# A change to a kernel

A Trainium2 kernel in raw Bass. Each change is traced through the code before it is run; then its result is given, and at the end why.

## The inputs

From the reference program:

~~~python
kernel_name = 'mk_gnn_resnorm_d2_gnn_r8_6b0fd6'
~~~

The reference program's inputs, by name, type and shape:

~~~text
x: float32 [6250, 256]
src: int32 [106250]
dst: int32 [106250]
edge_type_500: int32 [106250]
edge_weight: float32 [106250]
L1_gnn_relation_emb: float32 [500, 256]
L1_gnn_msg_w: float32 [4, 64, 64]
L1_gnn_msg_b: float32 [4, 64]
L1_gnn_upd_w: float32 [4, 64, 64]
L1_gnn_upd_b: float32 [4, 64]
L1_gnn_gate_w: float32 [1, 256]
L1_gnn_gate_b: float32 [1]
~~~

## The kernel

This version passes the check below. Parts that the changes do not touch are left out, as marked.

~~~python
from contextlib import ExitStack
import concourse.bass as bass
from concourse import mybir
ALU = mybir.AluOpType
ACT = mybir.ActivationFunctionType
F32 = mybir.dt.float32
BF16 = mybir.dt.bfloat16
I32 = mybir.dt.int32
AX_X = mybir.AxisListType.X
ds = bass.ds
P = 128
UNROLL = 4
COPIES = UNROLL
def build_gnn(nc, x, src, dst, edge_type, edge_weight, rel, msg_w, msg_b, upd_w, upd_b, gate_w, gate_b, out):
    N, C = x.shape
    H = C // 2
    E = src.shape[0]
    R = rel.shape[0]
    NB = -(-N // P)
    NBX = NB + 1
    LAST = N - (NB - 1) * P
    ER = max(d for d in range(1, P + 1) if E % d == 0)
    EC = E // ER
    T = -(-((E + NB * (P - 1)) // P) // (2 * UNROLL)) * 2 * UNROLL
    G = T // UNROLL
    PAIRS = G // 2
    RT = max(d for d in range(1, P + 1) if R % d == 0)
    RK = R // RT
    W0 = H + 2
    W1 = C + 2
    ROWS = -(-(N + P) // P) * P
    EPS = 1e-5
    B4 = 4
    CB = C // B4
    NCUM = NBX + 3
    FB = 5
    assert EC % FB == 0 and C == 2 * P
    rec_dram = nc.dram_tensor("edge_records", [E + P, 4], F32).ap()
    sum_dram = [nc.dram_tensor(f"source_sums_{k}", [ROWS, W0], F32).ap() for k in range(COPIES)]
    h_dram = nc.dram_tensor("scaled_nodes", [NB * P, W1], F32).ap()
    r_dram = nc.dram_tensor("gated_relations", [R, W1], F32).ap()
    x_halves = x.rearrange("n (h c) -> (n h) c", h=2)
    with ExitStack() as ctx:
        def sb(name, shape, dt):
            return ctx.enter_context(nc.sbuf_tensor(name, shape, dt))
        def sem(name):
            return ctx.enter_context(nc.semaphore(name))
        bank = [ctx.enter_context(nc.psum_tensor(f"bank{k}", [P, 512], F32)) for k in range(8)]
        nodes = sb("nodes", [P, NBX * C], F32)
# ... lines 50 to 53 left out
        tile_block = sb("tile_block", [1, T], I32)
# ... lines 55 to 97 left out
        ring = sb("ring", [P, 2 * UNROLL * W1 * 2], F32)
        hg = [ring[:, q * UNROLL * W1:(q + 1) * UNROLL * W1] for q in range(2)]
        rg = [ring[:, (2 + q) * UNROLL * W1:(3 + q) * UNROLL * W1] for q in range(2)]
        xg = [ring[:, q * UNROLL * H:(q + 1) * UNROLL * H] for q in range(2)]
        combined = [ring[:, (2 * H + q * W0) * UNROLL:(2 * H + (q + 1) * W0) * UNROLL] for q in range(2)]
        same = ring[:, 2 * (H + W0) * UNROLL:(3 * H + 2 * W0) * UNROLL]
        same_earlier = ring[:, (3 * H + 2 * W0) * UNROLL:(4 * H + 2 * W0) * UNROLL]
        spread_sb = ring[:, (4 * H + 2 * W0) * UNROLL:(5 * H + 2 * W0) * UNROLL]
# ... lines 106 to 114 left out
        gather_idx = [sb(f"gather_idx{q}", [P, UNROLL], I32) for q in range(2)]
        type_idx = [sb(f"type_idx{q}", [P, UNROLL], I32) for q in range(2)]
        scatter_idx = [sb(f"scatter_idx{q}", [P, UNROLL], I32) for q in range(2)]
        product = [sb(f"product{q}", [P, UNROLL * W1], F32) for q in range(2)]
        assert RK <= UNROLL
        rel_sb, rel_out = product[0][:, 0:RK * C], product[1][:, 0:RK * W1]
        sums4 = [ring[:, q * COPIES * W0:(q + 1) * COPIES * W0] for q in range(2)]
        sums = sb("sums", [P, W0], F32)
        y_node = [sb(f"y_node{q}", [P, C], F32) for q in range(2)]
        deg_dst = sb("deg_dst", [P, NB], F32)
# ... lines 125 to 168 left out
        idx_ready = sem("idx_ready")
        x_gathered = [sem(f"x_gathered{q}") for q in range(2)]
        local_ready = sem("local_ready")
        onehot_ready = sem("onehot_ready")
        onehot_w_ready = sem("onehot_w_ready")
        not_neg_ready = sem("not_neg_ready")
        valid_ready = sem("valid_ready")
        src_rel_ready = sem("src_rel_ready")
        key_ready = sem("key_ready")
        keys_spread = sem("keys_spread")
        same_ready = sem("same_ready")
        same_earlier_ready = sem("same_earlier_ready")
        n_earlier_ready = sem("n_earlier_ready")
        degree_ready = sem("degree_ready")
        first_ready = sem("first_ready")
        scatter_idx_ready = sem("scatter_idx_ready")
        spread_done = sem("spread_done")
        spread_copied = sem("spread_copied")
        summed = sem("summed")
        acc0_added = sem("acc0_added")
        combined_done = sem("combined_done")
        combined_copied = sem("combined_copied")
        added = sem("added")
        sums_in = [sem(f"sums_in{q}") for q in range(2)]
        block_summed = sem("block_summed")
        deg_src_ready = sem("deg_src_ready")
        rdeg_ready = sem("rdeg_ready")
        y_ready = sem("y_ready")
        stats_ready = sem("stats_ready")
        var_ready = sem("var_ready")
        eps_added = sem("eps_added")
        roots_ready = sem("roots_ready")
        rroots_ready = sem("rroots_ready")
        x1_ready = sem("x1_ready")
        deg_dst_ready = sem("deg_dst_ready")
        root_dst_ready = sem("root_dst_ready")
        dst_scale_ready = sem("dst_scale_ready")
        h_built = sem("h_built")
        h_stored = [sem(f"h_stored{q}") for q in range(2)]
        acc1_zero = sem("acc1_zero")
        idx1_ready = sem("idx1_ready")
        rows_gathered = [sem(f"rows_gathered{q}") for q in range(2)]
        local1_ready = sem("local1_ready")
        onehot1_ready = sem("onehot1_ready")
# ... lines 213 to 230 left out
        out_stored = [sem(f"out_stored{q}") for q in range(2)]
        def tiles(ap, n):
            return ap.rearrange("p (s c) -> p s c", s=n)
        block = ctx.enter_context(nc.Block())
        @block.sync
        def _(sp):
            def as_rows(a):
                return a.rearrange("(p c) -> p c", p=ER)
            sp.dma_start(dst_i, as_rows(dst)).then_inc(edges_in, 16)
            sp.dma_start(src_i, as_rows(src)).then_inc(edges_in, 16)
            sp.dma_start(wgt_f, as_rows(edge_weight)).then_inc(edges_in, 16)
            sp.dma_start(typ_i, as_rows(edge_type)).then_inc(edges_in, 16)
            sp.dma_start(next_dst[0:ER - 1, :], as_rows(dst)[1:ER, 0:1], allow_slow_non_contiguous=True).then_inc(edges_in, 16)
            sp.dma_start(tiles(nodes[:, 0:(NB - 1) * C], NB - 1),
                         x[0:(NB - 1) * P, :].rearrange("(b p) c -> p b c", p=P)).then_inc(x_in, 16)
            sp.wait_ge(tail_zero, 1)
            sp.dma_start(nodes[0:LAST, (NB - 1) * C:NB * C], x[(NB - 1) * P:N, :]).then_inc(x_tail_in, 16)
            sp.wait_ge(acc0_zero, 1)
            for k in range(COPIES):
                sp.dma_start(sum_dram[k].rearrange("(p r) c -> p (r c)", p=P),
                             acc0[:, 0:ROWS // P * W0]).then_inc(zeroed, 16)
            sp.wait_ge(tables_ready, 1)
            sp.wait_ge(rec_ready, 1)
            with sp.Fori(0, PAIRS) as i:
                for s in range(2 * UNROLL):
                    off = sp.value_load(tile_offset[0:1, ds(i * (2 * UNROLL) + s, 1)], min_val=0, max_val=E)
                    sp.dma_start(records[:, ds(i * (8 * UNROLL) + 4 * s, 4)],
                                 rec_dram[ds(off, P), :]).then_inc(rec_in, 16)
                sp.wait_ge(rec_in, i * (32 * UNROLL) + 32 * UNROLL)
                sp.sem_inc(wait_holder, 1)
            sp.wait_ge(added, G * UNROLL * 16)
            def load_sums(b, q):
                for k in range(COPIES):
                    sp.dma_start(sums4[q][:, k * W0:(k + 1) * W0], sum_dram[k][ds(b * P, P), :]).then_inc(sums_in[q], 16)
            def store_h(b, q, n):
                sp.wait_ge(h_built, n + 2)
                sp.dma_start(h_dram[ds(b * P, P), :], h_rows[q]).then_inc(h_stored[q], 16)
            load_sums(0, 0)
            load_sums(1, 1)
            with sp.Fori(0, (NB - 1) // 2 - 1) as i:
                for q in range(2):
                    sp.wait_ge(block_summed, i * 2 + (q + 1))
                    load_sums(i * 2 + (q + 2), q)
                    store_h(i * 2 + q, q, i * 2 + (q + 1))
            sp.wait_ge(block_summed, NB - 2)
            load_sums(NB - 1, 0)
            store_h(NB - 3, 0, NB - 2)
            store_h(NB - 2, 1, NB - 1)
            store_h(NB - 1, 0, NB)
            def store_out(b, q, n, rows=P):
                sp.wait_ge(out_built, n)
                sp.dma_start(out[ds(b * P, rows), :], y_out[q][0:rows, :]).then_inc(out_stored[q], 16)
            with sp.Fori(0, (NB - 1) // 2) as i:
                for q in range(2):
                    store_out(i * 2 + q, q, i * 2 + (q + 1))
            store_out(NB - 1, 0, NB, LAST)
            sp.wait_ge(out_stored[0], 16 * ((NB + 1) // 2))
            sp.wait_ge(out_stored[1], 16 * (NB // 2))
        @block.gpsimd
        def _(pool):
# ... lines 291 to 298 left out
            pool.iota(iota_t, pattern=[[1, T]], base=0, channel_multiplier=0,
                      allow_small_or_imprecise_dtypes=True).then_inc(const_iota, 1)
            pool.memset(nodes[:, (NB - 1) * C:NBX * C], 0.0).then_inc(tail_zero, 1)
            pool.memset(pad_rec[:, 0:1], float(2 * NBX * P)).then_inc(const_iota, 1)
            pool.memset(pad_rec[:, 1:4], 0.0).then_inc(const_iota, 1)
# ... lines 304 to 307 left out
                           tiles(rel_out[0:RT, :], RK)).then_inc(rel_stored, 16)
            pool.wait_ge(rec_built, 4)
            pool.wait_ge(disorder_set, 1)
            unsorted = pool.value_load(disorder[0:1, 0:1], min_val=0, max_val=2 * E)
            with pool.If(unsorted < 1):
                pool.dma_start(rec_dram[0:E, :].rearrange("(p c) f -> p (c f)", p=ER), rec4).then_inc(rec_stored, 16)
                pool.wait_ge(rec_stored, 16)
            with pool.Else():
                pool.wait_ge(pos_ready, 1)
                with pool.Fori(0, EC // FB) as j:
                    pool.tensor_copy(fb_idx[0:ER, :], pos_i[:, ds(j * FB, FB)]).then_inc(fb_copied, 1)
                    pool.tensor_copy(fb_rec[0:ER, :], rec4[:, ds(j * (4 * FB), 4 * FB)]).then_inc(fb_copied, 1)
                    pool.wait_ge(fb_copied, j * 2 + 2)
                    pool.sem_inc(wait_holder, 1)
                    for s in range(FB):
                        pool.indirect_dma_start(rec_dram[0:E, :], bass.IndirectOffsetOnAxis(ap=fb_idx[0:ER, s:s + 1], axis=0),
                                                fb_rec[0:ER, 4 * s:4 * s + 4], None).then_inc(rec_stored, 16)
                    pool.wait_ge(rec_stored, j * (16 * FB) + 16 * FB)
                    pool.sem_inc(wait_holder, 1)
            pool.wait_ge(pad_stored, 16)
            pool.sem_inc(rec_ready, 1)
            def gathers(n, q):
                pool.wait_ge(idx_ready, n)
                pool.wait_ge(summed, n)
                pool.sem_inc(wait_holder, 1)
                for s in range(UNROLL):
                    pool.indirect_dma_start(xg[q][:, s * H:(s + 1) * H], None, x_halves,
                                            bass.IndirectOffsetOnAxis(ap=gather_idx[q][:, s:s + 1], axis=0)
                                            ).then_inc(x_gathered[q], 16)
            def scatters(n, q, first=False):
                pool.wait_ge(scatter_idx_ready, n)
                pool.wait_ge(degree_ready, n)
                pool.wait_ge(combined_copied, n)
                if not first:
                    pool.wait_ge(added, (n - 1) * (16 * UNROLL))
                pool.sem_inc(wait_holder, 1)
                for s in range(UNROLL):
                    pool.indirect_dma_start(sum_dram[s], bass.IndirectOffsetOnAxis(ap=scatter_idx[q][:, s:s + 1], axis=0),
                                            combined[q][:, s * W0:(s + 1) * W0], None,
                                            compute_op=ALU.add).then_inc(added, 16)
            gathers(1, 0)
            pool.wait_ge(zeroed, 16 * COPIES)
            gathers(2, 1)
            scatters(1, 0, first=True)
            with pool.Fori(1, PAIRS) as i:
                gathers(i * 2 + 1, 0)
                scatters(i * 2, 1)
                gathers(i * 2 + 2, 1)
                scatters(i * 2 + 1, 0)
            scatters(G, 1)
            pool.wait_ge(rel_stored, 16)
            pool.wait_ge(h_stored[0], 16 * ((NB + 1) // 2))
            pool.wait_ge(h_stored[1], 16 * (NB // 2))
            with pool.Fori(0, PAIRS) as i:
                for q in range(2):
                    n = i * 2 + (q + 1)
                    pool.wait_ge(idx1_ready, n)
                    pool.wait_ge(product_ready, n)
                    pool.sem_inc(wait_holder, 1)
                    for s in range(UNROLL):
                        pool.indirect_dma_start(hg[q][:, s * W1:(s + 1) * W1], None, h_dram,
                                                bass.IndirectOffsetOnAxis(ap=gather_idx[q][:, s:s + 1], axis=0)
                                                ).then_inc(rows_gathered[q], 16)
                        pool.indirect_dma_start(rg[q][:, s * W1:(s + 1) * W1], None, r_dram,
                                                bass.IndirectOffsetOnAxis(ap=type_idx[q][:, s:s + 1], axis=0)
                                                ).then_inc(rows_gathered[q], 16)
            def add_bias(b, q, n):
                pool.wait_ge(bias_added, n)
                pool.sem_inc(wait_holder, 1)
                pool.tensor_tensor(x_bias[q], nodes[:, ds(b * C, C)], upd_bias[:, :], ALU.add).then_inc(x_bias_ready, 1)
            pool.wait_ge(product_ready, G + 2)
            with pool.Fori(0, (NB - 1) // 2) as i:
# ... lines 380 to 383 left out
        def _(act):
            def blocks(w):
                return [[w[0], w[1], w[2], w[3]], [w[1], w[0], w[3], w[2]],
                        [w[2], w[3], w[0], w[1]], [w[3], w[2], w[1], w[0]]]
# ... lines 388 to 408 left out
            for k in range(2):
                act.wait_ge(prep_pe, 3 + k)
                act.copy(both_t[:, k * C:(k + 1) * C], bank[6 + k][:, 0:C]).then_inc(fold_ready, 1)
            act.wait_ge(prep_pe, 5)
            act.copy(msg_bias[:, :], bank[5][:, 0:C]).then_inc(fold_ready, 1)
            act.wait_ge(gate_lin, RK + 1)
            act.activation(gate[0:RT, :], gate_z[0:RT, :], ACT.Sigmoid, bias=gate_bb[0:RT, :]).then_inc(gate_ready, 1)
            def rec_col(i, q, f):
                return records[:, ds(i * (8 * UNROLL) + 4 * UNROLL * q, 4 * UNROLL)].rearrange(
                    "p (s f) -> p s f", f=4)[:, :, f]
            def indices(i, q, peel):
                act.wait_ge(rec_in, i * (32 * UNROLL) + 32 * UNROLL)
                if not peel:
                    act.wait_ge(x_gathered[q], i * (16 * UNROLL))
                act.activation(gather_idx[q][:, :], rec_col(i, q, 1), ACT.Copy, scale=2.0, bias=1.0).then_inc(idx_ready, 1)
            def copies(i, q, peel):
                n = i * 2 + (q + 1)
                act.wait_ge(spread_done, n)
                act.copy(spread_sb, bank[2][:, :]).then_inc(spread_copied, 1)
                act.wait_ge(combined_done, n)
                if not peel:
                    act.wait_ge(added, (n - 2) * (16 * UNROLL))
                act.copy(tiles(combined[q], UNROLL)[:, :, 0:H], tiles(bank[3][:, :], UNROLL)).then_inc(combined_copied, 1)
            indices(0, 0, True)
            indices(0, 1, True)
            copies(0, 0, True)
            indices(1, 0, False)
            copies(0, 1, True)
            with act.Fori(1, PAIRS - 1) as i:
                indices(i, 1, False)
                copies(i, 0, False)
                indices(i + 1, 0, False)
                copies(i, 1, False)
            indices(PAIRS - 1, 1, False)
            copies(PAIRS - 1, 0, False)
            copies(PAIRS - 1, 1, False)
            act.sem_inc(h_built, 2)
            act.wait_ge(rel_stored, 16)
            act.wait_ge(deg_dst_ready, 1)
            act.activation(root_dst[:, :], deg_dst[:, :], ACT.Sqrt).then_inc(root_dst_ready, 1)
            def node_roots(q, n):
                act.wait_ge(eps_added, n)
                act.activation(roots[q][:, :], under_root[q][:, :], ACT.Sqrt).then_inc(roots_ready, 1)
            def scaled_rows(b, q, n, i):
                act.wait_ge(x1_ready, n)
                if i is not None:
                    act.wait_ge(h_stored[q], i * 16)
                act.mul(h_rows[q][:, 0:C], nodes[:, ds(b * C, C)], rroots[q][:, 0:1])
                act.copy(h_rows[q][:, C:C + 2], rroots[q][:, :]).then_inc(h_built, 1)
            node_roots(0, 1)
            node_roots(1, 2)
            scaled_rows(0, 0, 1, None)
            node_roots(0, 3)
            scaled_rows(1, 1, 2, None)
            with act.Fori(1, (NB - 1) // 2) as i:
                for q in range(2):
# ... lines 465 to 467 left out
            def indices1(i, q, peel):
                if not peel:
                    act.wait_ge(rows_gathered[q], i * (32 * UNROLL))
                act.copy(gather_idx[q][:, :], rec_col(i, q, 1))
                act.copy(type_idx[q][:, :], rec_col(i, q, 3)).then_inc(idx1_ready, 1)
            for q in range(2):
                indices1(0, q, True)
            with act.Fori(1, PAIRS) as i:
                for q in range(2):
                    indices1(i, q, False)
            def stage(b, q):
                act.copy(staged[q][:, 0:C], nodes[:, ds(b * C, C)])
                act.copy(staged[q][:, C:2 * C], acc1[:, ds(b * W1, C)]).then_inc(staged_ready, 1)
            def copy_turned(q, n):
                act.wait_ge(turned_done, n)
                act.copy(turned[q][:, :], bank[q][:, :]).then_inc(turned_copied, 1)
            def root(q, n):
                act.wait_ge(eps1_added, n)
                act.activation(roots[q][:, 1:2], under_root[q][:, 1:2], ACT.Sqrt).then_inc(std_ready, 1)
# ... lines 487 to 502 left out
        def _(dve):
            count = [0]
            def link(ins):
                count[0] += 1
                ins.then_inc(prep, 1)
                dve.wait_ge(prep, count[0])
# ... lines 509 to 511 left out
            dve.wait_ge(const_iota, 7)
            dve.tensor_scalar(ident[:, :], iota_free[:, :], iota_part[:, :], None, ALU.is_equal).then_inc(const_done, 1)
            dve.tensor_scalar(earlier[:, :], iota_free[:, :], iota_part[:, :], None, ALU.is_lt).then_inc(const_done, 1)
            dve.tensor_scalar(later[:, :], iota_free[:, :], iota_part[:, :], None, ALU.is_gt).then_inc(const_done, 1)
            dve.wait_ge(edges_in, 80)
            rec_fields = rec4.rearrange("p (c f) -> p f c", f=4)
# ... lines 518 to 556 left out
            TH = T // 2
# ... lines 558 to 563 left out
            link(dve.tensor_scalar(tile_offset[:, :], off_f, float(E), None, ALU.min))
            dve.tensor_scalar(tile_block[:, :], tile_base[0:1, :], 1.0 / P, None, ALU.mult).then_inc(tables_ready, 1)
            dve.wait_ge(weights_in, 16 * (2 * B4 * B4 + 5))
            link(dve.memset(rel_out[0:RT, :], 0.0))
# ... lines 568 to 571 left out
            dve.wait_ge(gate_lin, RK)
            dve.tensor_reduce(gate_z[0:RT, :], tiles(rel_out[0:RT, :], RK), AX_X, ALU.add).then_inc(gate_lin, 1)
            dve.wait_ge(gate_ready, 1)
            for k in range(RK):
                link(dve.tensor_scalar(rel_out[0:RT, k * W1:k * W1 + C], rel_sb[0:RT, k * C:(k + 1) * C],
                                       gate[0:RT, k:k + 1], None, ALU.mult))
            dve.tensor_copy(tiles(rel_out[0:RT, :], RK)[:, :, C:C + 1].rearrange("p k a -> p (k a)"),
                            gate[0:RT, :]).then_inc(rel_ready, 1)
            link(dve.tensor_copy(upd_bias[:, :].rearrange("p (c b) -> p b c", b=B4),
                                 bias_raw[:, :].rearrange("p (b c) -> p b c", b=B4)))
            unsorted = dve.value_load(disorder[0:1, 0:1], min_val=0, max_val=2 * E)
            with dve.If(unsorted > 0):
                dve.wait_ge(prep_pe, 9)
# ... lines 585 to 587 left out
                with dve.Fori(0, NB) as b:
                    base = b * 5 + (NB + 2)
                    dve.tensor_scalar(work_b, dst_f, limits[0:ER, ds(b, 1)], None, ALU.is_ge).then_inc(counted, 1)
                    dve.wait_ge(counted, base + 1)
                    dve.scalar_tensor_tensor(out=work_b, in0=dst_f, scalar=limits[0:ER, ds(b + 1, 1)], in1=work_b,
                                             op0=ALU.is_lt, op1=ALU.mult).then_inc(counted, 1)
                    dve.wait_ge(counted, base + 2)
                    dve.tensor_tensor_scan(work_c, ones[0:ER, 0:1].broadcast_to([ER, EC]), work_b,
                                           first_pos[0:ER, ds(b, 1)], ALU.mult, ALU.add).then_inc(counted, 1)
                    dve.wait_ge(counted, base + 3)
                    dve.tensor_tensor(work_c, work_c, work_b, ALU.mult).then_inc(counted, 1)
                    dve.wait_ge(counted, base + 4)
                    dve.tensor_tensor(pos, pos, work_c, ALU.add).then_inc(counted, 1)
                    dve.wait_ge(counted, base + 5)
                dve.tensor_copy(pos_i, pos).then_inc(pos_ready, 1)
            for q in range(2):
                link(dve.memset(combined[q], 0.0))
            dve.wait_ge(zeroed, 16 * COPIES)
            dve.wait_ge(x_in, 16)
            dve.wait_ge(x_tail_in, 16)
            def field(i, q, f):
                return records[:, ds(i * (8 * UNROLL) + 4 * UNROLL * q, 4 * UNROLL)].rearrange(
                    "p (s f) -> p s f", f=4)[:, :, f]
            def bcast(ap):
                return ap.unsqueeze(2).broadcast_to([P, UNROLL, P])
            def every(ap):
                return ap.unsqueeze(1).broadcast_to([P, UNROLL, P])
            def keys(i, q):
                n = i * 2 + (q + 1)
# ... lines 617 to 620 left out
                dve.wait_ge(local_ready, n)
                dve.tensor_scalar(not_neg[:, :], local[q][:, :], 0.0, None, ALU.is_ge).then_inc(not_neg_ready, 1)
                dve.wait_ge(not_neg_ready, n)
                dve.scalar_tensor_tensor(out=valid[:, :], in0=local[q][:, :], scalar=float(P), in1=not_neg[:, :],
                                         op0=ALU.is_lt, op1=ALU.mult).then_inc(valid_ready, 1)
                dve.wait_ge(valid_ready, n)
                dve.scalar_tensor_tensor(out=src_rel[q][:, :], in0=field(i, q, 1), scalar=spare[:, :], in1=valid[:, :],
                                         op0=ALU.subtract, op1=ALU.mult).then_inc(src_rel_ready, 1)
                dve.wait_ge(src_rel_ready, n)
                dve.tensor_scalar(src_key[q][:, :], src_rel[q][:, :], spare[:, :], None, ALU.add).then_inc(key_ready, 1)
                dve.wait_ge(summed, n)
                dve.tensor_tensor(tiles(onehot[q][:, :], UNROLL), every(iota_free[:, :]), bcast(local[q][:, :]),
                                  ALU.is_equal).then_inc(onehot_ready, 1)
                dve.wait_ge(onehot_ready, n)
                dve.tensor_tensor(tiles(onehot_w[q][:, :], UNROLL), tiles(onehot[q][:, :], UNROLL),
                                  bcast(field(i, q, 2)), ALU.mult).then_inc(onehot_w_ready, 1)
            def equal_sources(q, n):
                dve.wait_ge(keys_spread, n)
                dve.tensor_tensor(tiles(same, UNROLL), tiles(bank[q][:, :], UNROLL), bcast(src_key[q][:, :]),
                                  ALU.is_equal).then_inc(same_ready, 1)
            def first_of_equal(q, n, peel):
                dve.wait_ge(same_ready, n)
                dve.tensor_tensor(tiles(same_earlier, UNROLL), tiles(same, UNROLL), every(earlier[:, :]),
                                  ALU.mult).then_inc(same_earlier_ready, 1)
                if not peel:
                    dve.wait_ge(added, (n - 2) * (16 * UNROLL))
                dve.tensor_reduce(tiles(combined[q], UNROLL)[:, :, H], tiles(same, UNROLL), AX_X,
                                  ALU.add).then_inc(degree_ready, 1)
                dve.wait_ge(same_earlier_ready, n)
                dve.tensor_reduce(n_earlier[:, :], tiles(same_earlier, UNROLL), AX_X, ALU.add).then_inc(n_earlier_ready, 1)
                dve.wait_ge(n_earlier_ready, n)
                dve.scalar_tensor_tensor(out=first_rel[:, :], in0=n_earlier[:, :], scalar=0.0, in1=src_rel[q][:, :],
                                         op0=ALU.is_equal, op1=ALU.mult).then_inc(first_ready, 1)
                dve.wait_ge(first_ready, n)
                dve.tensor_scalar(scatter_idx[q][:, :], first_rel[:, :], spare[:, :], None,
                                  ALU.add).then_inc(scatter_idx_ready, 1)
            def add_sums(i, q, n):
                dve.wait_ge(summed, n + 2)
                for s in range(UNROLL):
                    b = dve.value_load(tile_block[0:1, ds(i * (2 * UNROLL) + (q * UNROLL + s), 1)], min_val=0, max_val=NB)
                    here = acc0[:, ds(b * W0, H + 1)]
                    dve.wait_ge(acc0_added, n * UNROLL + s)
                    dve.tensor_tensor(here, here, bank[4 + s // 2][:, (s % 2) * C:(s % 2) * C + H + 1],
                                      ALU.add).then_inc(acc0_added, 1)
            def edges0(i, peel=False, last=False):
                for q in range(2):
                    n = i * 2 + (q + 1)
                    equal_sources(q, n)
                    if q == 0:
                        keys(i, 1)
                    elif not last:
                        keys(i + 1, 0)
                    first_of_equal(q, n, peel)
                    add_sums(i, q, n)
            dve.sem_inc(acc0_added, UNROLL)
            keys(0, 0)
            edges0(0, peel=True)
# ... lines 678 to 681 left out
            dve.wait_ge(acc0_added, UNROLL * (G + 1))
            dve.tensor_scalar(deg_dst[:, :], acc0[:, 0:NB * W0].rearrange("p (b w) -> p b w", w=W0)[:, :, H], 1.0, None,
                              ALU.max).then_inc(deg_dst_ready, 1)
            dve.wait_ge(deg_dst_ready, 1)
# ... lines 686 to 689 left out
            def mean_and_var(q, n, y_sem, stats_sem, var_sem, eps_sem):
                dve.bn_stats(stats[:, :], y_node[q][:, :]).then_inc(stats_sem, 1)
                dve.wait_ge(stats_sem, n)
                dve.sem_inc(wait_holder, 1)
                dve.bn_aggr(mean_var[q][:, :], stats[:, :]).then_inc(var_sem, 1)
                dve.wait_ge(var_sem, n)
                dve.tensor_scalar(under_root[q][:, 1:2], mean_var[q][:, 1:2], EPS, None, ALU.add).then_inc(eps_sem, 1)
            def residual0(b, q, n, i):
                dve.wait_ge(sums_in[q], i * (16 * COPIES) + 16 * COPIES)
                dve.tensor_reduce(sums[:, :], sums4[q].rearrange("p (k c) -> p c k", k=COPIES), AX_X,
                                  ALU.add).then_inc(block_summed, 1)
                dve.wait_ge(block_summed, n)
                dve.tensor_scalar(under_root[q][:, 0:1], sums[:, H:H + 1], 1.0, None, ALU.max).then_inc(deg_src_ready, 1)
                dve.scalar_tensor_tensor(out=y_node[q][:, H:C], in0=acc0[:, ds(b * W0, H)], scalar=rdeg_dst[:, ds(b, 1)],
                                         in1=nodes[:, ds(b * C + H, H)], op0=ALU.mult, op1=ALU.add).then_inc(y_ready, 1)
                dve.wait_ge(deg_src_ready, n)
                dve.reciprocal(rdeg_src[:, :], under_root[q][:, 0:1]).then_inc(rdeg_ready, 1)
                dve.wait_ge(rdeg_ready, n)
                dve.scalar_tensor_tensor(out=y_node[q][:, 0:H], in0=sums[:, 0:H], scalar=rdeg_src[:, 0:1],
                                         in1=nodes[:, ds(b * C, H)], op0=ALU.mult, op1=ALU.add).then_inc(y_ready, 1)
                dve.wait_ge(y_ready, n * 2)
                mean_and_var(q, n, y_ready, stats_ready, var_ready, eps_added)
            def normalise0(b, q, n):
                dve.wait_ge(roots_ready, n)
                dve.wait_ge(h_built, n)
                dve.reciprocal(rroots[q][:, :], roots[q][:, :]).then_inc(rroots_ready, 1)
                dve.wait_ge(rroots_ready, n)
                dve.tensor_scalar(nodes[:, ds(b * C, C)], y_node[q][:, :], mean_var[q][:, 0:1], rroots[q][:, 1:2],
                                  ALU.subtract, ALU.mult).then_inc(x1_ready, 1)
            residual0(0, 0, 1, 0)
# ... lines 720 to 726 left out
            def onehots(i, q):
                n = i * 2 + (q + 1)
                dve.tensor_tensor(local[q][:, :], field(i, q, 0),
                                  tile_base[:, ds(i * (2 * UNROLL) + q * UNROLL, UNROLL)],
                                  ALU.subtract).then_inc(local1_ready, 1)
                dve.wait_ge(local1_ready, n)
                dve.wait_ge(summed1, n)
                dve.tensor_tensor(tiles(onehot_w[q][:, :], UNROLL), every(iota_free[:, :]), bcast(local[q][:, :]),
                                  ALU.is_equal).then_inc(onehot1_ready, 1)
            def products(i, q):
                dve.wait_ge(rows_gathered[q], i * (32 * UNROLL) + 32 * UNROLL)
                dve.tensor_tensor(product[q][:, :], hg[q], rg[q], ALU.mult).then_inc(product_ready, 1)
            def add_sums1(i, q):
                n = i * 2 + (q + 1)
                dve.wait_ge(summed1, n + 2)
                for s in range(UNROLL):
                    b = dve.value_load(tile_block[0:1, ds(i * (2 * UNROLL) + (q * UNROLL + s), 1)], min_val=0, max_val=NB)
                    here = acc1[:, ds(b * W1, C + 1)]
                    dve.wait_ge(acc1_added, n * UNROLL + s)
                    dve.tensor_tensor(here, here, bank[4 * q + s][:, 0:C + 1], ALU.add).then_inc(acc1_added, 1)
            dve.sem_inc(product_ready, 2)
            dve.sem_inc(acc1_added, UNROLL)
# ... lines 749 to 767 left out
            def residual1(b, q, n):
                dve.wait_ge(linear_done, n)
                dve.scalar_tensor_tensor(out=agg_part, in0=msg_bias[:, :], scalar=acc1[:, ds(b * W1 + C, 1)],
                                         in1=bank[4 + q][:, 0:C], op0=ALU.mult, op1=ALU.add).then_inc(agg_ready, 1)
                dve.wait_ge(agg_ready, n)
                dve.scalar_tensor_tensor(out=y_node[q][:, :], in0=agg_part, scalar=dst_scale[:, ds(b, 1)],
                                         in1=bank[2 + q][:, 0:C], op0=ALU.mult, op1=ALU.add).then_inc(linear_taken, 1)
                dve.wait_ge(linear_taken, n + 2)
                dve.wait_ge(x_bias_ready, n)
                dve.tensor_tensor(y_node[q][:, :], y_node[q][:, :], x_bias[q], ALU.add).then_inc(bias_added, 1)
                dve.wait_ge(bias_added, n + 2)
                mean_and_var(q, n, bias_added, stats1_ready, var1_ready, eps1_added)
            def normalise1(q, n, i):
                dve.wait_ge(std_ready, n)
                dve.reciprocal(rroots[q][:, 1:2], roots[q][:, 1:2]).then_inc(rstd_ready, 1)
                dve.wait_ge(rstd_ready, n)
                if i is not None:
                    dve.wait_ge(out_stored[q], i * 16)
                dve.tensor_scalar(y_out[q], y_node[q][:, :], mean_var[q][:, 0:1], rroots[q][:, 1:2],
                                  ALU.subtract, ALU.mult).then_inc(out_built, 1)
# ... lines 788 to 791 left out
            residual1(1, 1, 2)
            normalise1(0, 1, None)
            residual1(2, 0, 3)
            normalise1(1, 2, None)
            with dve.Fori(1, (NB - 1) // 2) as i:
                residual1(i * 2 + 1, 1, i * 2 + 2)
# ... lines 798 to 802 left out
        def _(pe):
# ... lines 804 to 806 left out
            for k in range(2):
                for o in range(2):
                    mm = pe.transpose(bank[6 + k][:, o * P:(o + 1) * P],
                                      w_nat[:, (2 + o) * C + k * P:(2 + o) * C + (k + 1) * P], ident[:, :])
                mm.then_inc(prep_pe, 1)
            pe.wait_ge(fold_ready, 2)
            for k in range(2):
                for o in range(2):
                    mm = pe.matmul(bank[6 + k][:, 0:C], w_nat[:, o * C + k * P:o * C + (k + 1) * P],
                                   upd_t[:, o * C:(o + 1) * C], start=(o == 0), stop=(o == 1))
                mm.then_inc(prep_pe, 1)
            for o in range(2):
                mm = pe.matmul(bank[5][:, 0:C], bias_col[:, o:o + 1].broadcast_to([P, P]),
                               upd_t[:, o * C:(o + 1) * C], start=(o == 0), stop=(o == 1))
            mm.then_inc(prep_pe, 1)
            pe.wait_ge(counted, NB)
            pe.matmul(bank[4][0:NBX, 0:1], cum[0:ER, 0:NBX], ones[0:ER, 0:1], start=True, stop=True)
# ... lines 824 to 831 left out
            TH = T // 2
            for k in range(2):
                for f in range(2):
                    mm = pe.matmul(bank[4 + 2 * k + f][:, 0:TH],
                                   starts[0:NBX, (7, 5)[f]:(7, 5)[f] + 1].broadcast_to([NBX, P]),
                                   in_block[:, k * TH:(k + 1) * TH], start=True, stop=True)
            mm.then_inc(prep_pe, 1)
            pe.matmul(bank[3][0:ER, 0:NBX], later[0:ER, 0:ER], bucket[0:ER, :], start=True, stop=False)
            pe.matmul(bank[3][0:ER, 0:NBX], ones[0:ER, 0:ER], cum[0:ER, 0:NBX], start=False,
                      stop=True).then_inc(prep_pe, 1)
            pe.sem_inc(summed, 2)
            pe.wait_ge(x_in, 16)
            pe.wait_ge(x_tail_in, 16)
            pe.wait_ge(tables_ready, 1)
            def spread_keys(q, n):
                pe.wait_ge(key_ready, n)
                for s in range(UNROLL):
                    mm = pe.matmul(bank[q][:, s * P:(s + 1) * P], src_key[q][:, s:s + 1].broadcast_to([P, P]),
                                   ident[:, :], start=True, stop=True)
                mm.then_inc(keys_spread, 1)
            def edges0(i, last=False):
                for q in range(2):
                    n = i * 2 + (q + 1)
                    pe.wait_ge(onehot_w_ready, n)
                    pe.wait_ge(same_ready, n)
                    for s in range(UNROLL):
                        mm = pe.matmul(bank[2][:, s * P:(s + 1) * P], onehot_w[q][:, s * P:(s + 1) * P],
                                       same[:, s * P:(s + 1) * P], start=True, stop=True)
                    mm.then_inc(spread_done, 1)
                    if not (last and q):
                        spread_keys(1 - q, n + 1)
                    pe.wait_ge(x_gathered[q], i * (16 * UNROLL) + 16 * UNROLL)
                    pe.wait_ge(acc0_added, n * UNROLL)
                    for s in range(UNROLL):
                        c0 = (s % 2) * C
                        pe.matmul(bank[4 + s // 2][:, c0:c0 + H], onehot_w[q][:, s * P:(s + 1) * P],
                                  xg[q][:, s * H:(s + 1) * H], start=True, stop=True)
                        mm = pe.matmul(bank[4 + s // 2][:, c0 + H:c0 + H + 1], onehot[q][:, s * P:(s + 1) * P],
                                       ones_bf[:, :], start=True, stop=True)
                    mm.then_inc(summed, 1)
                    pe.wait_ge(spread_copied, n)
                    for s in range(UNROLL):
                        b = pe.value_load(tile_block[0:1, ds(i * (2 * UNROLL) + (q * UNROLL + s), 1)],
                                          min_val=0, max_val=NB)
                        mm = pe.matmul(bank[3][:, s * P:(s + 1) * P], spread_sb[:, s * P:(s + 1) * P],
                                       nodes[:, ds(b * C, H)], start=True, stop=True)
                    mm.then_inc(combined_done, 1)
            spread_keys(0, 1)
            with pe.Fori(0, PAIRS - 1) as i:
                edges0(i)
            edges0(PAIRS - 1, last=True)
            pe.sem_inc(summed1, 2)
            with pe.Fori(0, PAIRS) as i:
                for q in range(2):
                    n = i * 2 + (q + 1)
                    pe.wait_ge(onehot1_ready, n)
                    pe.wait_ge(product_ready, n + 2)
                    pe.wait_ge(acc1_added, n * UNROLL)
                    for s in range(UNROLL):
                        mm = pe.matmul(bank[4 * q + s][:, 0:C + 1], onehot_w[q][:, s * P:(s + 1) * P],
                                       product[q][:, s * W1:s * W1 + C + 1], start=True, stop=True)
                    mm.then_inc(summed1, 1)
            def turn(q, n):
                pe.wait_ge(staged_ready, n)
                for k in range(4):
                    mm = pe.transpose(bank[q][:, k * P:(k + 1) * P], staged[q][:, k * P:(k + 1) * P], ident[:, :])
                mm.then_inc(turned_done, 1)
            def node_products(q, n):
                pe.wait_ge(turned_copied, n)
                pe.wait_ge(linear_taken, n)
                for m, w in enumerate((upd_t, both_t)):
                    for k in range(2):
                        mm = pe.matmul(bank[2 + 2 * m + q][:, 0:C], turned[q][:, (2 * m + k) * P:(2 * m + k + 1) * P],
                                       w[:, k * C:(k + 1) * C], start=(k == 0), stop=(k == 1))
                mm.then_inc(linear_done, 1)
            pe.wait_ge(acc1_added, UNROLL * (G + 1))
            turn(0, 1)
# ... lines 909 to 913 left out
_INS = ['x', 'src', 'dst', 'edge_type_500', 'edge_weight', 'L1_gnn_relation_emb', 'L1_gnn_msg_w', 'L1_gnn_msg_b',
        'L1_gnn_upd_w', 'L1_gnn_upd_b', 'L1_gnn_gate_w', 'L1_gnn_gate_b']
def kernel(**inputs):
# ... lines 917 to 919 left out
    from concourse.bass_utils import run_bass_kernel_spmd as _run
    nc = _bacc.Bacc("TRN2", target_bir_lowering=False, num_devices=1)
    arrays, args = {}, []
    for name in _INS:
        a = _np.ascontiguousarray(inputs[name])
        arrays[f"in_{name}_dram"] = a
        args.append(nc.dram_tensor(f"in_{name}_dram", a.shape, _mybir.dt.from_np(a.dtype), kind="ExternalInput").ap())
    shape = tuple(inputs['x'].shape)
    args.append(nc.dram_tensor("out_0_dram", shape, _mybir.dt.float32, kind="ExternalOutput").ap())
# ... lines 929 to 932 left out
~~~

## The check

Each version is built for the chip and then run in the instruction-level simulator with its race detector on. The run must end, and the outputs must be finite and agree with the reference within bounds. A version can fail by a data race, a semaphore race, a deadlock, NaN or inf, wrong values, a read of memory that it has not written, or a refusal by the build. The simulator fills memory that was never written with NaN and refuses most reads of bytes that still belong to an earlier tile. The race detector takes semaphore waits and drains, with what follows from them, as order. Queue order serves between TensorE's matmuls and transposes, except in the row-tile case below; on another engine it does not order a compute instruction's write after an earlier compute instruction's read, whatever the distance. It also counts as data races, when nothing orders them, two engines on one PSUM bank and 32-partition quadrant, reads included; two matmuls from different row tiles of one tiling mode into one bank and quadrant; and two Pool instructions in which different Q7 cores both read or both write the same 16 partitions, the cores being counted from each operand's start partition. A wait on an engine's compute instruction covers its earlier compute instructions. Most reads of SBUF or PSUM bytes last written under another tensor's name are refused, padding included.

## Change 1, to the kernel above

~~~diff
--- before.py
+++ after.py
@@ -188,7 +188,7 @@
         acc0_added = sem("acc0_added")
         combined_done = sem("combined_done")
         combined_copied = sem("combined_copied")
-        added = sem("added")
+        added = [sem(f"added{s}") for s in range(UNROLL)]
         sums_in = [sem(f"sums_in{q}") for q in range(2)]
         block_summed = sem("block_summed")
         deg_src_ready = sem("deg_src_ready")
@@ -258,7 +258,9 @@
                                  rec_dram[ds(off, P), :]).then_inc(rec_in, 16)
                 sp.wait_ge(rec_in, i * (32 * UNROLL) + 32 * UNROLL)
                 sp.sem_inc(wait_holder, 1)
-            sp.wait_ge(added, G * UNROLL * 16)
+            for s in range(UNROLL):
+                sp.wait_ge(added[s], G * 16)
+            sp.wait_ge(summed, G + 2)
             def load_sums(b, q):
                 for k in range(COPIES):
                     sp.dma_start(sums4[q][:, k * W0:(k + 1) * W0], sum_dram[k][ds(b * P, P), :]).then_inc(sums_in[q], 16)
@@ -326,35 +328,45 @@
                     pool.sem_inc(wait_holder, 1)
             pool.wait_ge(pad_stored, 16)
             pool.sem_inc(rec_ready, 1)
-            def gathers(n, q):
+            def may_gather(n):
                 pool.wait_ge(idx_ready, n)
                 pool.wait_ge(summed, n)
                 pool.sem_inc(wait_holder, 1)
-                for s in range(UNROLL):
-                    pool.indirect_dma_start(xg[q][:, s * H:(s + 1) * H], None, x_halves,
-                                            bass.IndirectOffsetOnAxis(ap=gather_idx[q][:, s:s + 1], axis=0)
-                                            ).then_inc(x_gathered[q], 16)
-            def scatters(n, q, first=False):
+            def gather(s, q):
+                pool.indirect_dma_start(xg[q][:, s * H:(s + 1) * H], None, x_halves,
+                                        bass.IndirectOffsetOnAxis(ap=gather_idx[q][:, s:s + 1], axis=0)
+                                        ).then_inc(x_gathered[q], 16)
+            def may_add(n):
                 pool.wait_ge(scatter_idx_ready, n)
                 pool.wait_ge(degree_ready, n)
                 pool.wait_ge(combined_copied, n)
+                pool.sem_inc(wait_holder, 1)
+            def add_rows(s, q, n, first=False):
                 if not first:
-                    pool.wait_ge(added, (n - 1) * (16 * UNROLL))
-                pool.sem_inc(wait_holder, 1)
+                    pool.wait_ge(added[s], (n - 1) * 16)
+                    pool.sem_inc(wait_holder, 1)
+                pool.indirect_dma_start(sum_dram[s], bass.IndirectOffsetOnAxis(ap=scatter_idx[q][:, s:s + 1], axis=0),
+                                        combined[q][:, s * W0:(s + 1) * W0], None,
+                                        compute_op=ALU.add).then_inc(added[s], 16)
+            def gathers_and_adds(n, q, first=False):
+                may_gather(n + 1)
+                gather(0, 1 - q)
+                may_add(n)
                 for s in range(UNROLL):
-                    pool.indirect_dma_start(sum_dram[s], bass.IndirectOffsetOnAxis(ap=scatter_idx[q][:, s:s + 1], axis=0),
-                                            combined[q][:, s * W0:(s + 1) * W0], None,
-                                            compute_op=ALU.add).then_inc(added, 16)
-            gathers(1, 0)
+                    if s:
+                        gather(s, 1 - q)
+                    add_rows(s, q, n, first)
+            may_gather(1)
+            for s in range(UNROLL):
+                gather(s, 0)
             pool.wait_ge(zeroed, 16 * COPIES)
-            gathers(2, 1)
-            scatters(1, 0, first=True)
+            gathers_and_adds(1, 0, first=True)
             with pool.Fori(1, PAIRS) as i:
-                gathers(i * 2 + 1, 0)
-                scatters(i * 2, 1)
-                gathers(i * 2 + 2, 1)
-                scatters(i * 2 + 1, 0)
-            scatters(G, 1)
+                gathers_and_adds(i * 2, 1)
+                gathers_and_adds(i * 2 + 1, 0)
+            may_add(G)
+            for s in range(UNROLL):
+                add_rows(s, 1, G)
             pool.wait_ge(rel_stored, 16)
             pool.wait_ge(h_stored[0], 16 * ((NB + 1) // 2))
             pool.wait_ge(h_stored[1], 16 * (NB // 2))
@@ -427,7 +439,8 @@
                 act.copy(spread_sb, bank[2][:, :]).then_inc(spread_copied, 1)
                 act.wait_ge(combined_done, n)
                 if not peel:
-                    act.wait_ge(added, (n - 2) * (16 * UNROLL))
+                    for s in range(UNROLL):
+                        act.wait_ge(added[s], (n - 2) * 16)
                 act.copy(tiles(combined[q], UNROLL)[:, :, 0:H], tiles(bank[3][:, :], UNROLL)).then_inc(combined_copied, 1)
             indices(0, 0, True)
             indices(0, 1, True)
@@ -643,7 +656,8 @@
                 dve.tensor_tensor(tiles(same_earlier, UNROLL), tiles(same, UNROLL), every(earlier[:, :]),
                                   ALU.mult).then_inc(same_earlier_ready, 1)
                 if not peel:
-                    dve.wait_ge(added, (n - 2) * (16 * UNROLL))
+                    for s in range(UNROLL):
+                        dve.wait_ge(added[s], (n - 2) * 16)
                 dve.tensor_reduce(tiles(combined[q], UNROLL)[:, :, H], tiles(same, UNROLL), AX_X,
                                   ALU.add).then_inc(degree_ready, 1)
                 dve.wait_ge(same_earlier_ready, n)
@@ -860,6 +874,13 @@
                     mm.then_inc(spread_done, 1)
                     if not (last and q):
                         spread_keys(1 - q, n + 1)
+                    pe.wait_ge(spread_copied, n)
+                    for s in range(UNROLL):
+                        b = pe.value_load(tile_block[0:1, ds(i * (2 * UNROLL) + (q * UNROLL + s), 1)],
+                                          min_val=0, max_val=NB)
+                        mm = pe.matmul(bank[3][:, s * P:(s + 1) * P], spread_sb[:, s * P:(s + 1) * P],
+                                       nodes[:, ds(b * C, H)], start=True, stop=True)
+                    mm.then_inc(combined_done, 1)
                     pe.wait_ge(x_gathered[q], i * (16 * UNROLL) + 16 * UNROLL)
                     pe.wait_ge(acc0_added, n * UNROLL)
                     for s in range(UNROLL):
@@ -869,13 +890,6 @@
                         mm = pe.matmul(bank[4 + s // 2][:, c0 + H:c0 + H + 1], onehot[q][:, s * P:(s + 1) * P],
                                        ones_bf[:, :], start=True, stop=True)
                     mm.then_inc(summed, 1)
-                    pe.wait_ge(spread_copied, n)
-                    for s in range(UNROLL):
-                        b = pe.value_load(tile_block[0:1, ds(i * (2 * UNROLL) + (q * UNROLL + s), 1)],
-                                          min_val=0, max_val=NB)
-                        mm = pe.matmul(bank[3][:, s * P:(s + 1) * P], spread_sb[:, s * P:(s + 1) * P],
-                                       nodes[:, ds(b * C, H)], start=True, stop=True)
-                    mm.then_inc(combined_done, 1)
             spread_keys(0, 1)
             with pe.Fori(0, PAIRS - 1) as i:
                 edges0(i)
~~~

### Trace

1. The hunks in order.
- `added` becomes four semaphores, `added[s]`.
- SP, before `load_sums`: waits on each `added[s]` at `G * 16` and a new wait `summed >= G + 2`.
- Pool: `gathers`/`scatters` become `gathers_and_adds(n, q)`, which interleaves gathers of group n+1 into `xg[1-q]` with adds of group n from `combined[q]` into `sum_dram[s]`. Each add waits on its own `added[s]`.
- ACT `copies` and DVE `first_of_equal`: four waits at `(n - 2) * 16`.
- PE `edges0`: the bank 3 matmuls (`combined_done`) now precede the bank 4/5 matmuls (`summed`).

2. Counts of `added[s]`. Group 1 issues with `first=True` and takes each semaphore to 16. Group 2 waits for `(2-1)*16 = 16`. A middle group n=7 waits for 96. The last, `add_rows(s, 1, G)`, waits for `(G-1)*16` and leaves `G*16`, which is SP's value. At most one DMA is in flight per semaphore, so a partial count of a later DMA cannot stand in for an earlier one. That is the hazard in the Trainium skill's "DMA: Bandwidth & Descriptors", and its rule for accumulating DMAs on the same bytes is met too: copy s is touched again only after the full previous count. Different s use different DRAM tensors. The four-to-one split loses no order within a tensor.

3. Pool loop coverage. The straight part gathers group 1, waits for `zeroed`, then runs n=1 with q=0, gathering group 2 into `xg[1]`. In `Fori(1, PAIRS)`, i=1 runs n=2 (q=1, gathers 3 into `xg[0]`) and n=3 (q=0, gathers 4 into `xg[1]`). At i=PAIRS-1, n=G-2 and G-1, gathering G. The tail adds G from `combined[1]`; G is even, so q=1 is right. Every group is gathered once and added once.

4. Is `xg[1-q]` free when group n+1 lands? `may_gather(n + 1)` waits `summed >= n+1`. PE starts that semaphore at 2, so this means group n-1 is summed, the last reader of that half. The three gathers issued after `may_add(n)` come later still. `gather_idx[1-q]` is ready by `idx_ready`, and ACT rewrites it only after `x_gathered[q] >= i*64`, all four gathers of the earlier use.

5. Are `combined[q]` and `scatter_idx[q]` free? Group 3 writes wait for 16 on all four semaphores, meaning the four adds of group 1 landed. DVE writes column H and `scatter_idx[q]` after the same waits; ACT writes columns 0 to H after its own. Pool reads after `scatter_idx_ready`, `degree_ready` and `combined_copied` at n, and `may_add(n)` precedes every add. Ordered.

6. PE reordering, bank 3. Group n's matmuls overwrite what ACT reads in `copies` of n-1. The earlier place had `spread_copied >= n` in front, and the moved block carries the same wait. ACT's spread copy of n is issued after its bank 3 copy of n-1, and a wait on an engine's compute instruction covers its earlier compute instructions. The bank is released.

7. PE reordering, bank 2 and `spread_sb`. PE writes bank 2 for n+1 only after passing `spread_copied >= n`. ACT writes `spread_sb` for n after `spread_done >= n`, which follows PE's bank 3 matmuls of n-1 in program order. `same` is rewritten after `keys_spread >= n`, later than PE's `spread_done` block of n-1. These orders survive the move.

8. Banks 4 and 5. PE still waits `acc0_added >= n*UNROLL`; DVE starts it at 4, so group 2 needs 8, which is reached after group 1's four adds. DVE reads them after `summed >= n + 2`. Banks 0 and 1: `spread_keys` of n+1 waits `key_ready`, issued by DVE after `equal_sources` of n-1. Neither changes.

9. What relied on `combined_done` implying `summed`? Previously, complete adds of G implied that PE had finished reading `xg`. `sums4[0]` covers ring columns 0 to 519 and `sums4[1]` 520 to 1039, over `xg` (0 to 1023) and the first 16 columns of `combined[0]`. With only `added`, the loads could overtake PE's sums of G. SP's new `sp.wait_ge(summed, G + 2)` is PE's final value, 2+G, and closes that; the four `added` waits close the 16 columns.

10. ACT's first writes of `gather_idx` in `indices1`: `combined_done` of G no longer implies that G's gathers landed. ACT waits for `deg_dst_ready`, which DVE issues after `acc0_added >= UNROLL*(G+1)`, hence after `summed >= G+2` and PE's `x_gathered` wait. DVE's overwrite of `nodes` in `normalise0` also follows `summed >= G+2`, which now covers the bank 3 matmuls as well. The `hg`/`rg` gathers of the second phase follow `h_stored`, downstream of all this.

11. Does the interleave make a cycle? The last three gathers of n+1 need `combined_copied(n)`. That needs `combined_done(n)`, then `spread_copied(n)` and `key_ready(n+1)`. The latter follows DVE's `add_sums` of n-1, which needs `summed` of n-1 and `x_gathered` of n-1; those gathers were issued with the adds of n-2. ACT's `indices` of n+1, ahead of its `copies` of n, also needs, of the gathers, only those of n-1.

12. Start of the chain: group 1's gathers are issued plainly. For n=1, Pool needs `summed >= 2`, the preset, and `combined_copied >= 1`. PE reaches the bank 3 matmuls of group 1 without any gather. At n=2, `may_gather(3)` needs group 1 summed, which uses group 1's gathers. `scatter_idx_ready(n)` follows `keys` of n+1, which waits for group n-1 summed. The stages of n+1 that group n waits behind need no gathers or sums later than those of n-1, and every other edge points to an earlier group or an earlier stage of the same one, so no cycle shows. At the end, PE's sums of G need gathers of G, issued in n=G-1; the tail add needs `combined_copied(G)`, independent of Pool's later waits.

13. Legality. Three more semaphores join roughly ninety printed ones, below the 256 on the core, of which some are reserved. The moved matmuls keep their operands, and `tile_block` is guarded by `tables_ready`. `wait_holder` takes more increments and has no printed wait; the Trainium skill does not give a ceiling for a semaphore's value. Part of `keys` and DVE's middle loop call are left out, so their unprinted waits are not checked.

14. Weighing: no fault survives on the printed lines. The riskiest access is the load into `sums4` over `xg` while PE may still sum group G, closed by `sp.wait_ge(summed, G + 2)`. Next is the per-copy accumulation, closed by `pool.wait_ge(added[s], (n - 1) * 16)`. The forecast is a pass, with the remaining doubt in unseen lines.

Verdict before the run: it passes the check (chance of passing: 91 in 100).

### Result

The version passed the check.

## Why change 1 passed

A near version failed with a data race:

~~~text
RaceCondition: Single-core race (core 0)
WRITE(ring) without proper synchronization with prior op READ(ring) which is PE instruction #4413, but this WRITE is only synchronized with PE instructions through #4412. The current op is SDMA packets on HWDGE queue of SP (qSPDynamicHW) engines 0,1,2,3,4,5,6,7,8,9,10,11,12,13,14,15 (#894 on engine 0).
Prior Instruction I-3390 :  PE Matmult wait:S[acc0_added]>=880 out=[dt.float32@bank4_set:[[512, 128], [1, 128]]] in=[dt.float32@ring_set+512:[[4128, 128], [1, 128]], dt.float32@onehot_w1_set:[[512, 128], [1, 128]]] start_tensor_calc=True stop_tensor_calc=True tile_size=(128, 128) tile_position=(0, 0) 
[cut]
~~~

From that version to this one:

~~~diff
--- before.py
+++ after.py
@@ -261,4 +261,5 @@
             for s in range(UNROLL):
                 sp.wait_ge(added[s], G * 16)
+            sp.wait_ge(summed, G + 2)
             def load_sums(b, q):
                 for k in range(COPIES):
~~~

The weak place is the handover from group sums to `load_sums`. Moving PE's bank 3 matmuls ahead of the bank 4/5 ones makes `combined_done` fire before PE reads `xg` for the same group. The complete `added[s]` counts then no longer imply that PE has finished group G. `sums4[0]` takes ring columns 0 to 519 and `sums4[1]` 520 to 1039, over `xg` at 0 to 1023. `sp.wait_ge(summed, G + 2)` waits for PE's last `summed` increment (2 preset plus G).

The near version lacks only that line. Its message names `acc0_added>=880`, which is `n * UNROLL` with n = G = 220, reading `ring_set+512` with `onehot_w1` into bank 4. That is `xg[1]`, s = 0, columns 512 to 639. SP's write is ordered only through PE #4412, one instruction before the reader #4413; #4412 is likely the last bank 3 matmul of group G. The message does not print the DMA's address; the loads that overlap those columns are k = 3 of `sums4[0]` (390 to 519) and k = 0 of `sums4[1]` (520 to 649).

The deciding rule, that a wait covers an engine only up to the instruction that signals, comes from the message and the code. In the kernel before the change, `summed` preceded `combined_done` in PE order, so the old `added` wait covered these reads.

On a chip. No chip run of this version is shown, and a pass in the simulator leaves that open.

The trace in hindsight. The forecast was right. Step 9 decided it: it asked what had relied on `combined_done` implying `summed`, gave the overlap of `sums4` with `xg` and the first 16 columns of `combined[0]`, and closed it with the new SP wait. The near run confirms that this wait is needed. The counts hold: group 7 waits for 96, and `acc0_added` ends at `UNROLL * (G + 1)`. Steps 11 and 12 on deadlock, and the `wait_holder` doubt in step 13, are settled by the pass for the simulator only. Step 13 leaves open the omitted part of `keys` and DVE's omitted middle loop call, on which the cycle argument in step 11 partly rests.

To carry over. When two signalling blocks on one engine swap places, list what later waits inferred from the old order, especially where another phase reuses the same buffer. Each reader that the early signal no longer covers needs a wait or an explicit drain that covers it, by its own signal or through others that follow it, as in step 10.
